# A change to a kernel

A Trainium2 kernel in raw Bass. Each change is traced through the code before it is run; then its result is given, and at the end why.

## The inputs

From the reference program:

~~~python
kernel_name = 'mk_macaron_d2_jaxref_r8_988ce7'
~~~

The reference program's inputs, by name, type and shape:

~~~text
L0_attn_x: float32 [4, 512, 128]
L0_attn_Wq: float32 [128, 128]
L0_attn_bq: float32 [128]
L0_attn_Wk: float32 [128, 128]
L0_attn_bk: float32 [128]
L0_attn_Wv: float32 [128, 128]
L0_attn_bv: float32 [128]
L0_attn_Wo: float32 [128, 128]
L0_attn_bo: float32 [128]
L0_attn_phase: float32 [16, 3]
L0_attn_threshold: float32 []
L0_attn_temperature: float32 []
L0_ffn_wqkv: float32 [2, 128, 1536]
L0_ffn_q_scale: float32 [2, 64]
L0_ffn_k_scale: float32 [2, 64]
L0_ffn_wo: float32 [2, 512, 128]
L0_ffn_ln_g: float32 [2, 128]
L0_ffn_ln_b: float32 [2, 128]
L0_ffn_w1: float32 [2, 128, 682]
L0_ffn_b1: float32 [2, 682]
L0_ffn_w2: float32 [2, 341, 128]
L0_ffn_b2: float32 [2, 128]
L1_attn_qkv_w: float32 [128, 384]
L1_attn_qkv_b: float32 [384]
L1_attn_qn_scale: float32 [8]
L1_attn_qn_bias: float32 [8]
L1_attn_kn_scale: float32 [8]
L1_attn_kn_bias: float32 [8]
L1_attn_ttt_gate: float32 [128, 512]
L1_attn_ttt_val: float32 [128, 512]
L1_attn_ttt_proj: float32 [512, 128]
L1_attn_proj_w: float32 [128, 128]
L1_attn_proj_b: float32 [128]
L1_ffn_ln_gamma: float32 [128]
L1_ffn_ln_beta: float32 [128]
L1_ffn_router_w: float32 [128, 8]
L1_ffn_gate_up_w: float32 [8, 128, 1024]
L1_ffn_down_w: float32 [8, 512, 128]
L1_ffn_shared_gate_up_w: float32 [128, 256]
L1_ffn_shared_down_w: float32 [128, 128]
~~~

## The kernel

This version passes the check below. Parts that the changes do not touch are left out, as marked.

~~~python
import numpy as np
import concourse.bass as bass
from concourse import mybir
from contextlib import ExitStack
F32 = mybir.dt.float32
BF16 = mybir.dt.bfloat16
F32R = mybir.dt.float32r
U32 = mybir.dt.uint32
I32 = mybir.dt.int32
ALU = mybir.AluOpType
ACT = mybir.ActivationFunctionType
AX = mybir.AxisListType
B, L, D = 4, 512, 128
P = 128
TPB = L // P
# ... lines 16 to 21 stand in the diff
NCH = INNER // P
UNITS = 2 * TPB
NH, HD = 16, 8
# ... lines 25 to 27 left out
A_SCALE = float(1.0 / np.sqrt(HD))
MASK_CLAMP = 40.0
MF = 6
E, F, FS = 8, 512, 128
# ... lines 32 to 35 left out
GRAD_SCALE = 2.0 / (B * L * D)
LS = 36
# ... lines 38 to 44 stand in the diff
C_BLK = C_TRI + E * E
C_TOK = C_BLK + NBLOCKS
C_N = C_TOK + 2 * B * TPB
def shape_constants():
    c = np.zeros((P, C_N), np.float32)
# ... lines 50 to 56 stand in the diff
    first = ok & ((r[:, None] >= WINDOW) | (j >= WINDOW))
    c[:, C_MASK:C_MASK + P] = np.where(first, 0.0, -1e30)
    c[:, C_MASK + P:C_MASK + 2 * P] = np.where(ok, 0.0, -1e30)
    c[:, C_BEFORE:C_BEFORE + P] = r[:, None] < r[None]
    c[:, C_RAMP:C_RAMP + E] = E - np.arange(E)
# ... lines 62 to 71 left out
def rotary_tables():
    half = np.arange(0, DH, 2, dtype=np.float32)
    inv = (np.float32(1.0) / np.float32(10000.0) ** (half / np.float32(DH))).astype(np.float32)
    t = np.arange(L, dtype=np.float32)
    fr = (t[:, None] * inv[None]).astype(np.float32).astype(np.float64)
# ... lines 77 to 87 stand in the diff
    return np.tile(t[None], (NH, 1, 1)).astype(np.float32)
START = 1
CARRY = 512
def at(n, per, k=0):
    return n * per + k
def reuse(n, per, k, depth):
    return at(n, per, k - depth + 1 if k >= depth else 0)
def build(nc, I, out, stop=None):
    ctx = ExitStack()
    with ctx:
# ... lines 98 to 108 left out
        def s(name):
            name = carried[name][0] if name in carried else name
            if name not in sems:
                sems[name] = ctx.enter_context(nc.semaphore(name))
            return sems[name]
        def sb(name, shape, dt=F32):
            return ctx.enter_context(nc.sbuf_tensor(name, shape, dt))
        PS = ctx.enter_context(nc.psum_tensor("PS", [P, 8, 512], F32))
# ... lines 117 to 121 left out
        xs_dram = [nc.dram_tensor(f"sorted_x{m}", (NBLOCKS * P, XW), F32).ap() for m in range(2)]
        ys_dram = nc.dram_tensor("expert_y", (2 * B * L + NBLOCKS * P, D), F32).ap()
# ... lines 124 to 130 stand in the diff
        route_b = sb("route_b", [P, 2 * P], BF16)
        ones_b, before_b = route_b[:, 0:P], route_b[:, P:2 * P]
        col = sb("col", [P, 8])
        c_eps, c_tiny, c_norm, c_1e6, c_one, c_zero, c_neg = (col[:, i:i + 1] for i in range(7))
        fcol = sb("fcol", [P, DEPTH, 16])
# ... lines 136 to 158 left out
        def carve(shape, dt=F32):
# ... lines 160 to 167 left out
                return a
# ... lines 169 to 177 stand in the diff
        stage_memory(big)
# ... lines 179 to 187 stand in the diff
        if stop:
# ... lines 189 to 220 left out
        def ln_scale(e, gamma, beta, dst, free=()):
# ... lines 222 to 227 left out
            v.tensor_scalar(dst, lnt[:], beta, None, ALU.add).then_inc(s("ln_done"), 1)
        def ln_dve(src, e, mean_bank, gamma, beta, dst, free=()):
            ln_centre(src, e, mean_bank)
            ln_scale(e, gamma, beta, dst, free)
        def product(pe, bank, weights, hi, lo, first=True, last=True):
            w_hi, w_lo = weights
            pe.matmul(bank, w_hi, hi, start=first, stop=False)
            pe.matmul(bank, w_hi, lo, start=False, stop=False)
            return pe.matmul(bank, w_lo, hi, start=False, stop=last)
# ... lines 237 to 248 stand in the diff
        gl = carve([3, L])
        assert taken[0] <= end
        taken[0] = end
        qs = carve([NCH, L])
        ks = carve([NCH, WINDOW + L])
        vs = carve([2, TPB, INNER])
# ... lines 255 to 257 left out
        nmax, psum_, pinv = (carve([2, 4]) for _ in range(3))
# ... lines 259 to 265 stand in the diff
        def e_input(f, b):
            return first_ln[f"ffn{f}"] + max(2 * b - 1, 0)
# ... lines 268 to 306 stand in the diff
                    product(pe, PS[:, 5 + i % 2, :], (h_hi[:, off:off + P], h_lo[:, off:off + P]), wqkv_hi[:, layer, 2 * INNER:],
# ... lines 308 to 328 stand in the diff
                pe.wait_ge(s("pT_ready"), START + at(N, UNITS, u))
                for t in range(TPB):
                    tr = pe.transpose(PS[:, 2, t * P:(t + 1) * P], pn[:, u % 2, t, :], ident)
                tr.then_inc(s("pT_done"), 1)
            def values(r, c):
# ... lines 334 to 337 left out
                pe.wait_ge(s("pT_ready"), START + at(N, UNITS, 2 * c + 2))
                pe.wait_ge(s("oT_ready"), START + at(N, NCH, c))
                for t in range(TPB):
                    for w in range(2):
                        for par in range(2):
                            u = 2 * c + par
                            mm = pe.matmul(PS[DH * par:DH * par + DH, 4, t * P + w * WINDOW:t * P + (w + 1) * WINDOW],
# ... lines 345 to 348 left out
            def attended(r):
                N, layer, b = of_row(f, r)
                pe.wait_ge(s("oT_ready"), START + at(N, NCH, NCH))
                pe.wait_ge(s("y_added"), START + N)
                for c in range(NCH):
                    mm = pe.matmul(PS[:, 3, :], wo[:, layer, c, :], oT[:, c, :], start=c == 0, stop=c == NCH - 1)
                mm.then_inc(s("wo_ready"), 1)
            def hidden_mean(r):
                pe.wait_ge(s("h2_ready"), START + at(of_row(f, r)[0], 2, 2))
# ... lines 358 to 360 left out
            def hidden_gates(r):
                N, layer, b = of_row(f, r)
                pe.wait_ge(s("ln_done"), START + e_hidden(f, r) + 1)
# ... lines 364 to 369 stand in the diff
            def hidden_linear(r):
                N, layer, b = of_row(f, r)
                for c, (o, n) in enumerate(HCH):
                    pe.wait_ge(s("gelu_ready"), START + at(N, 3, c + 1))
                    pe.matmul(PS[0:n, 5 + c, :], w1[:, layer, o:o + n], ln2[:], start=True, stop=True).then_inc(s("ffn_proj"), 1)
            def hidden_out(r, last_ln):
                N, layer, b = of_row(f, r)
                pe.wait_ge(s("ln_rstd_step"), START + at(last_ln, 2, 1))
                for c, (o, n) in enumerate(HCH):
                    pe.wait_ge(s("hid_ready"), START + at(N, 3, c + 1))
                    mm = pe.matmul(PS[:, 3, :], w2[0:n, layer, c, :], hid[0:n, c, :], start=c == 0, stop=c == 2)
                mm.then_inc(s("ffn_out"), 1)
            def row(r):
# ... lines 383 to 415 left out
                def proj(j):
                    if nx is not None:
                        project(nx, j)
                def total(j):
                    if nx is not None:
                        sums(nx, j)
# ... lines 422 to 452 stand in the diff
            pe.wait_ge(s("low_by_dve"), START + FFN_SPLITS * (f + 1))
# ... lines 454 to 461 left out
        def ffn_act(act, f):
            def entered(r):
                N, layer, b = of_row(f, r)
                if layer == 0:
# ... lines 466 to 468 left out
                act.wait_ge(s("v_proj"), START + at(N, 2 * TPB))
# ... lines 470 to 485 stand in the diff
                N = of_row(f, r)[0]
                if i == 0:
                    act.wait_ge(s("pv_done"), START + at(N, UNITS))
                act.wait_ge(s("v_proj"), START + at(N, 2 * TPB, i + 1))
                act.activation(vs[:, i // TPB, i % TPB, :], PS[:, 5, :], ACT.Copy).then_inc(s("v_act"), 1)
            def exponentials(r, u):
                N = of_row(f, r)[0]
                act.wait_ge(s("nmax_ready"), START + at(N, UNITS, u + 1))
                act.wait_ge(s("p_normed"), START + reuse(N, UNITS, u, 2))
# ... lines 495 to 497 left out
            def take_heads(r, c):
                N = of_row(f, r)[0]
                act.wait_ge(s("pv_done"), START + at(N, UNITS, 2 * c + 2))
                if c == 0:
                    act.wait_ge(s("wo_ready"), START + at(N, 1))
                act.activation(oT[:, c, :], PS[:, 4, :], ACT.Copy).then_inc(s("oT_ready"), 1)
            def hidden_input(r):
                N, layer, b = of_row(f, r)
                act.wait_ge(s("wo_added"), START + at(N, 1, 1))
# ... lines 507 to 513 stand in the diff
                                   bias=fcol[0:n, layer, 10 + c:11 + c]).then_inc(s("gelu_ready"), 1)
                act.preload_act_table_set("natural_log_exp_and_others")
            def row(r):
# ... lines 517 to 545 left out
                def square(j):
                    if nx is not None:
                        squares(nx, j)
                def norm(j):
                    if nx is not None:
# ... lines 551 to 586 stand in the diff
            for r in range(ROWS):
# ... lines 588 to 592 left out
        def ffn_dve(v, f):
            def entered(r):
                N, layer, b = of_row(f, r)
# ... lines 596 to 600 left out
                v.tensor_copy(h_hi[0:64, WINDOW:], y[0:64, b, :]).then_inc(s("h_ready"), 1)
                v.wait_ge(s("h_ready"), START + at(N, 4, 2))
                v.tensor_tensor(h_lo[0:64, WINDOW:], y[0:64, b, :], h_hi[0:64, WINDOW:].bitcast(F32),
                                ALU.subtract).then_inc(s("h_ready"), 1)
                v.tensor_tensor(h_lo[64:128, WINDOW + 1:WINDOW + L], y[64:128, b, 0:L - 1],
# ... lines 606 to 628 stand in the diff
                    v.wait_ge(s("pv_done"), START + at(N, UNITS))
                v.wait_ge(s("v_proj"), START + at(N, 2 * TPB, i + 1))
                v.tensor_copy(vs[:, i // TPB, i % TPB, :], PS[:, 6, :]).then_inc(s("v_dve"), 1)
            def maxima(r, u):
                N = of_row(f, r)[0]
                v.wait_ge(s("scores_ready"), START + at(N, UNITS, u + 1))
                v.wait_ge(s("p_exp"), START + at(N, TPB * UNITS, TPB * (u - 1) if u >= 2 else 0))
                v.tensor_reduce(nmax[:, u % 2, :], PS[:, u % 2, :].rearrange("p (a b) -> p a b", a=TPB), AX.X,
                                ALU.max, negate=True).then_inc(s("nmax_ready"), 1)
            def inverse(r, u):
                N = of_row(f, r)[0]
                v.wait_ge(s("p_exp"), START + at(N, TPB * UNITS, TPB * u + TPB))
                v.wait_ge(s("p_normed"), START + reuse(N, UNITS, u, 2))
                v.reciprocal(pinv[:, u % 2, :], psum_[:, u % 2, :]).then_inc(s("pinv_ready"), 1)
            def take_turned(r, u):
                N = of_row(f, r)[0]
                v.wait_ge(s("pT_done"), START + at(N, UNITS, u + 1))
                v.wait_ge(s("pv_done"), START + reuse(N, UNITS, u, 2))
                v.tensor_copy(pT[:, u % 2, :, :].rearrange("p a b -> p (a b)"), PS[:, 2, :]).then_inc(s("pT_ready"), 1)
            def attended(r):
                N, layer, b = of_row(f, r)
# ... lines 650 to 656 left out
            def hidden_scale(r):
                N, layer, b = of_row(f, r)
                ln_scale(e_hidden(f, r), fcol[:, layer, 4:5], fcol[:, layer, 5:6], ln2)
            def hidden(r):
                N, layer, b = of_row(f, r)
                for c, (o, n) in enumerate(HCH):
                    v.wait_ge(s("ffn_proj"), START + at(N, 6, 4 + c))
                    v.scalar_tensor_tensor(hid[0:n, c, :], PS[0:n, 5 + c, :], fcol[0:n, layer, 7 + c:8 + c],
                                           gl[0:n, c, :], ALU.add, ALU.mult).then_inc(s("hid_ready"), 1)
            def added(r):
                N, layer, b = of_row(f, r)
# ... lines 668 to 673 left out
            def row(r):
# ... lines 675 to 695 left out
                inverse(r, 2)
                inverse(r, 3)
                take_turned(r, 2)
                maxima(r, 4)
                maxima(r, 5)
# ... lines 701 to 710 stand in the diff
                inverse(r, 5)
                def rotated(j):
                    if nx is not None:
                        rotate(nx, j)
                def scale(j):
                    if nx is not None:
                        scaled(nx, j)
                rotated(0)
# ... lines 719 to 747 stand in the diff
                v.wait_ge(s("weights_high"), START + FFN_SPLITS * f + k + 1)
# ... lines 749 to 764 stand in the diff
            hidden_centre(r)
            hidden_scale(r)
            hidden(r)
            added(r)
        def ffn_pool(g, f):
            def rotated(r, j):
# ... lines 771 to 803 stand in the diff
                g.tensor_copy(h[:, 0:WINDOW + 1], zeros).then_inc(s("pads_zero"), 1)
            g.memset(ks[:, :, 0:WINDOW], 0.0).then_inc(s("pads_zero"), 1)
# ... lines 806 to 811 left out
        ang, turns, ang_f, sc = (carve([8]) for _ in range(4))
        turns_i = turns.bitcast(I32)
        phase = carve([8])
        def load_sync(sp):
            sp.dma_start(phase[0:NH, :], I["phase"]).then_inc(s("phase_loaded"), 16)
# ... lines 817 to 826 stand in the diff
            sp.wait_ge(s("mask_rows"), START + 2)
            sp.dma_start(mq_dram.rearrange("h f n -> h (f n)"), m_q[0:NH].rearrange("p a b -> p (a b)")).then_inc(s("mask_stored"), 16)
            sp.dma_start(mk_dram.rearrange("h f n -> h (f n)"), m_k[0:NH].rearrange("p a b -> p (a b)")).then_inc(s("mask_stored"), 16)
            for name, dst in (("sgu", sgu), ("sdn", sdn), ("rw", rw), ("mcol", mcol)):
                sp.dma_start(dst[:], I[name]).then_inc(s("late_loads"), 16)
            for name, dst in (("tqkv", tqkv), ("tcol", tcol), ("th_g", th_g), ("th_v", th_v), ("th_pT", th_pT),
                              ("th_p", th_p), ("tpw", tpw)):
                sp.dma_start(dst[:], I[name]).then_inc(s("late_loads"), 16)
        def load_experts(sp, m):
            sp.wait_ge(s("x_ready"), START + x_of("ttt" if m else "moe0"))
            for e in range(E):
                sp.dma_start(gu[:, e, :], I["gu"][:, e, :]).then_inc(s(f"experts{e // 4}_loaded"), 16)
                sp.dma_start(dn[:, e, :, :], I["dn"][:, e, :, :]).then_inc(s(f"experts{e // 4}_loaded"), 16)
        def load_dve(v):
            for i, val in enumerate((LN_EPS, 2.0 ** -60, 0.5 * LS * LN2, 1e-6, 1.0, 0.0, -0.5 * LS * LN2)):
# ... lines 842 to 848 stand in the diff
            for t in range(TPB):
# ... lines 850 to 859 stand in the diff
                steps[0] += 1
                ins.then_inc(s("mask_step"), 1)
                v.wait_ge(s("mask_step"), START + steps[0])
            h = slice(0, NH)
# ... lines 864 to 966 left out
            def square(b):
                c, q, r, t = ATT_LN[b % 2]
                act.wait_ge(s("ln_centred"), START + b + first_ln["attn"] + 1)
                act.activation(q[:], c[:], ACT.Square).then_inc(s("ln_squared"), 1)
# ... lines 971 to 1017 left out
            def scale(b):
                c, q, r, t = ATT_LN[b % 2]
                v.wait_ge(s("ln_rstd_step"), START + at(b + first_ln["attn"], 2, 2))
                if b >= 2:
                    v.wait_ge(s("a_proj"), START + 3 * (b - 1))
                v.tensor_tensor(xn[:, b % 2, :], c[:], r[:], ALU.mult).then_inc(s("ln_done"), 1)
                v.sem_inc(s("ln_scaled_done"), 1)
            def values(b):
                v.wait_ge(s("a_proj"), START + at(b, 3, 3))
                v.tensor_tensor(v_all[:, b * TPB:(b + 1) * TPB, :], PS[:, 3 * (b % 2) + 2, :].rearrange("p (a b) -> p a b", a=TPB),
                                bv_row[:].unsqueeze(1).broadcast_to([P, TPB, P]), ALU.add).then_inc(s("a_values"), 1)
# ... lines 1029 to 1052 left out
        OUT_ROWS = 32
# ... lines 1054 to 1178 left out
            def values(i, st):
                act.wait_ge(s("a_pv"), START + at(i, STEPS, st + 1))
                hp, b = st // B, st % B
                if b == 0:
                    act.wait_ge(s("o_stored%d" % hp), START + at(i, STORES))
                act.activation(o_sb[:, hp, b, :], PS[:, 6, 0:P], ACT.Copy).then_inc(s("o_copied"), 1)
# ... lines 1185 to 1247 left out
        NT = B * TPB
# ... lines 1249 to 1295 left out
        SH_HIDDEN = ((mh_hi, mh_lo), tuple(a.rearrange("p a b -> p (a b)") for a in (xh, xl)))
# ... lines 1297 to 1317 left out
                    v.tensor_tensor(lo, w, hi.bitcast(F32), ALU.subtract).then_inc(s("low_by_dve"), 1)
# ... lines 1319 to 1442 left out
            def square(b):
                c, q, r, t = LN_SETS[b % 2]
                act.wait_ge(s("ln_centred"), START + b + first_ln[f"moe{m}"] + 1)
                act.activation(q[:], c[:], ACT.Square).then_inc(s("ln_squared"), 1)
# ... lines 1447 to 1520 left out
            def scale(b):
                c, q, r, t = LN_SETS[b % 2]
                e = b + first_ln[f"moe{m}"]
                v.wait_ge(s("ln_rstd_step"), START + at(e, 2, 2))
                v.scalar_tensor_tensor(t[:], c[:], mcol[:, 0:1], r[:], ALU.mult, ALU.mult).then_inc(s("ln_scaled_done"), 1)
                v.wait_ge(s("ln_scaled_done"), START + e + 1)
                v.tensor_scalar(m_next[:, b, :], t[:], mcol[:, 1:2], None, ALU.add).then_inc(s("ln_done"), 1)
# ... lines 1528 to 1714 left out
        X = [carve([TH]) for _ in range(3)]
        XT = [carve([4, D]) for _ in range(3)]
# ... lines 1717 to 1725 left out
        T_SETS = ((t_xn, raw, rsq, rlog), (x_two, raw_two, rsq_two, rlog_two))
# ... lines 1727 to 1792 left out
            def square(b):
                c, q, r, t = T_LN[b % 2]
                act.wait_ge(s("ln_centred"), START + first + b + 1)
                act.activation(q, c, ACT.Square).then_inc(s("ln_squared"), 1)
# ... lines 1797 to 1808 left out
            def norm(b):
                c, n = at(b, 4), T_SETS[b % 2][3]
                act.wait_ge(s("t_sums"), CARRY + b + 1)
                act.wait_ge(s("t_scaled"), START + 2 * max(b - 1, 0))
                act.activation(n, PS[:, 3:5, :], ACT.Ln, bias=c_tiny, scale=2.0 ** LS).then_inc(s("t_norm_step"), 1)
                act.wait_ge(s("t_norm_step"), START + c + 1)
                act.activation(n, n, ACT.Exp, bias=c_neg, scale=0.5).then_inc(s("t_norm_step"), 1)
            def inverse(b):
                c, n = at(b, 4), T_SETS[b % 2][3]
                act.wait_ge(s("t_norm_step"), START + c + 2)
                act.activation(n, n, ACT.Ln, bias=c_1e6).then_inc(s("t_norm_step"), 1)
                act.wait_ge(s("t_norm_step"), START + c + 3)
                act.activation(n, n, ACT.Exp, scale=-1.0).then_inc(s("t_norm_step"), 1)
# ... lines 1822 to 1851 left out
            def scale(b):
                c, q, r, t = T_LN[b % 2]
                v.wait_ge(s("ln_rstd_step"), START + at(first + b, 2, 2))
                v.wait_ge(s("t_proj"), START + 3 * max(b - 1, 0))
                v.tensor_tensor(T_SETS[b % 2][0], c, r, ALU.mult).then_inc(s("ln_done"), 1)
                v.sem_inc(s("ln_scaled_done"), 1)
            def values(b):
                v.wait_ge(s("t_proj"), START + at(b, 3, 3))
                v.tensor_scalar(vT[:, b, :], PS[:, 2, :], tcol[:, 6:7], GRAD_SCALE, ALU.add, ALU.mult).then_inc(s("t_values"), 1)
# ... lines 1861 to 2109 left out
        def apply_pe(pe):
            pe.wait_ge(s("theta_ready"), START + 8)
            with pe.Fori(0, B) as b:
                def down(c):
# ... lines 2114 to 2116 left out
                    mm = pe.matmul(PS[:, 4, :], th_p[:, c, :], hT[:, c, :], start=c == 0, stop=c == 3)
# ... lines 2118 to 2138 left out
        def apply_dve(v):
            with v.Fori(0, B) as b:
# ... lines 2141 to 2147 left out
                v.scalar_tensor_tensor(xT[:, b, :], PS[:, 5, :], tcol[:, 7:8], xT[:, b, :], ALU.add, ALU.add).then_inc(s("x_ready"), 1)
# ... lines 2149 to 2151 left out
        def _(sp):
            load_sync(sp)
            fill_slots(sp)
# ... lines 2155 to 2161 stand in the diff
            for m in range(2):
                if f"moe{m}" in run:
# ... lines 2164 to 2166 left out
            sp.dma_start(out, xT[:]).then_inc(s("out_stored"), 16)
# ... lines 2168 to 2170 left out
        def _(pe):
# ... lines 2172 to 2192 left out
        def _(act):
# ... lines 2194 to 2211 left out
                    apply_act(act)
# ... lines 2213 to 2219 stand in the diff
                    v.wait_ge(s("x_ready"), START + x_of(st))
# ... lines 2221 to 2237 left out
        def _(g):
# ... lines 2239 to 2257 left out
def _layouts(i):
# ... lines 2259 to 2275 stand in the diff
    w2 = pad(g["L0_ffn_w2"].transpose(0, 2, 1), 3 * P).reshape(DEPTH, D, 3, P).transpose(3, 0, 2, 1)
    ac = np.zeros((P, 8), wqkv.dtype)
# ... lines 2278 to 2284 left out
    for n, v in enumerate([np.tile(g["L1_attn_" + k], NH) for k in ("qn_scale", "qn_bias", "kn_scale", "kn_bias")]
                          + list(g["L1_attn_qkv_b"].reshape(3, D)) + [g["L1_attn_proj_b"]]):
        tc[:, n] = v
    return {
# ... lines 2289 to 2295 stand in the diff
        "aw": f(np.stack([g["L0_attn_W" + k] for k in "qkvo"], 1)),
        "acol": ac, "bv_row": f(np.tile(g["L0_attn_bv"][None], (P, 1))),
        "gu": f(g["L1_ffn_gate_up_w"].transpose(1, 0, 2)),
        "dn": f(g["L1_ffn_down_w"].reshape(E, FCH, P, D).transpose(2, 0, 1, 3)),
# ... lines 2300 to 2316 left out
~~~

## The check

Each version is built for the chip and then run in the instruction-level simulator with its race detector on. The run must end, and the outputs must be finite and agree with the reference within bounds. A version can fail by a data race, a semaphore race, a deadlock, NaN or inf, wrong values, a read of memory that it has not written, or a refusal by the build. The simulator fills memory that was never written with NaN and refuses most reads of bytes that still belong to an earlier tile.

## Change 1, to the kernel above

~~~diff
--- before.py
+++ after.py
@@ -16,6 +16,8 @@
 LN_EPS = 1e-5
 DEPTH, HEADS, DH, WINDOW = 2, 8, 64, 64
 INNER = HEADS * DH
+HALF = DH // 2
+GROUP = P // HALF
 QK_SCALE = 8.0
 HID = 341
 HCH = [(0, 128), (128, 128), (256, HID - 256)]
@@ -38,7 +40,7 @@
 LN2 = float(np.log(2.0))
 NBLOCKS = B * L * 2 // P + E - 1
 XW = D + 1
-C_ID, C_ONES, C_BEFORE, C_BLK64, C_BLK8, C_MASK = 0, 128, 256, 384, 512, 640
+C_ID, C_ONES, C_BEFORE, C_BLK32, C_BLK8, C_MASK = 0, 128, 256, 384, 512, 640
 C_RAMP = 896
 C_FULL = C_RAMP + E
 C_TRI = C_FULL + 16
@@ -50,7 +52,7 @@
     r = np.arange(P)
     c[:, C_ID:C_ID + P] = np.eye(P)
     c[:, C_ONES:C_ONES + P] = 1.0
-    c[:, C_BLK64:C_BLK64 + P] = (r[:, None] // DH == r[None] // DH)
+    c[:, C_BLK32:C_BLK32 + P] = (r[:, None] // HALF == r[None] // HALF)
     c[:, C_BLK8:C_BLK8 + P] = (r[:, None] // HD == r[None] // HD)
     i, j = r[:, None] % WINDOW, r[None]
     ok = (j >= i) & (j <= i + WINDOW)
@@ -77,11 +79,9 @@
     base = (half + np.float32(0.4 * DH)) / np.float32(1.4 * DH)
     power = (t - L // 2) / np.float32(WINDOW // 2)
     sc = base[None].astype(np.float64) ** power[:, None].astype(np.float64)
-    two = lambda a: np.concatenate([a, a], 1).T
-    cos, sin, sc = two(np.cos(fr)), two(np.sin(fr)), two(sc)
-    sign = np.where(np.arange(DH) < DH // 2, -1.0, 1.0)[:, None]
-    tabs = [cos * sc * QK_SCALE, sign * sin * sc * QK_SCALE, cos / sc, sign * sin / sc]
-    return np.stack([np.tile(a, (2, 1)) for a in tabs], 1).astype(np.float32)
+    cos, sin, sc = np.cos(fr).T, np.sin(fr).T, sc.T
+    tabs = [cos * sc * QK_SCALE, sin * sc * QK_SCALE, cos / sc, sin / sc]
+    return np.stack([np.tile(a, (GROUP, 1)) for a in tabs], 1).astype(np.float32)
 def position_tables():
     pos = (np.arange(L, dtype=np.float32) / np.float32(L) * np.float32(2 * np.pi)).astype(np.float64)
     t = np.stack([np.sin(pos), np.cos(pos), np.sin(pos / 2), np.cos(pos / 2)])
@@ -124,7 +124,7 @@
         xT = sb("xT", [P, B, L])
         con = sb("con", [P, C_N])
         ident, ones = con[:, C_ID:C_ID + P], con[:, C_ONES:C_ONES + P]
-        blk64, blk8 = con[:, C_BLK64:C_BLK64 + P], con[:, C_BLK8:C_BLK8 + P]
+        blk32, blk8 = con[:, C_BLK32:C_BLK32 + P], con[:, C_BLK8:C_BLK8 + P]
         mean_w = sb("mean_w", [P, P])
         ident_b = sb("ident_b", [P, P], BF16)
         mask_b = sb("mask_b", [P, TPB, P], BF16)
@@ -169,9 +169,8 @@
             names = "abcd"[:len(shape)]
             return a.rearrange(f"p ({' '.join(names)}) -> p {' '.join(names)}", **dict(zip(names, shape)))
         stage_memory(big)
-        rot = carve([DEPTH, 4, L])
+        rot = carve([4, L])
         wqkv = carve([DEPTH, 3 * INNER])
-        wswap = carve([DEPTH, 2 * HEADS, 2, DH // 2])
         wo = carve([DEPTH, NCH, D])
         w1 = carve([DEPTH, 2 * HID])
         w2 = carve([DEPTH, 3, D])
@@ -179,9 +178,8 @@
         gu = carve([E, 2 * F])
         dn = carve([E, FCH, D])
         stage_memory(big_r)
-        carve([DEPTH, 4, L], F32R)
+        carve([4, L], F32R)
         wqkv_lo = carve([DEPTH, 3 * INNER], F32R)
-        wswap_lo = carve([DEPTH, 2 * HEADS, 2, DH // 2], F32R)
         stage_memory(big_r)
         gu_lo = carve([E, 2 * F], F32R)
         STAGES = ["load", "ffn0", "attn", "ffn1", "moe0", "ttt", "moe1"]
@@ -237,12 +235,14 @@
         stage_memory(arena_r)
         h_hi, h_lo = carve([WINDOW + L], F32R), carve([WINDOW + L], F32R)
         wqkv_hi = carve([DEPTH, 3 * INNER], F32R)
-        wswap_hi = carve([DEPTH, 2 * HEADS, 2, DH // 2], F32R)
         memory[0] = arena
         y = carve([B, L])
-        t_sq = carve([2, L])
+        t_sq = carve([2, 2, L])
+        t_sum = carve([2, L])
         start = taken[0]
-        t_cos, t_sin, t_rot, t_rn = (carve([2, L]) for _ in range(4))
+        t_prod = carve([2, 4, L])
+        t_rot = carve([2, 2, L])
+        t_rn = carve([2, L])
         end, taken[0] = taken[0], start
         hid = carve([3, L])
         taken[0] = end - 3 * L
@@ -259,7 +259,7 @@
         oT = carve([NCH, L])
         h2 = carve([L])
         ln2 = carve([L])
-        PIECES = 2 * NCH
+        PAIRS = 4
         ROWS = B * DEPTH
         def of_row(f, r):
             return B * DEPTH * f + r, r // B, r % B
@@ -268,39 +268,40 @@
         def e_hidden(f, r):
             return first_ln[f"ffn{f}"] + (2 * r + 2 if r < B - 1 else r + B)
         def ffn_weights():
-            return [(w[:, layer], hi[:, layer], lo[:, layer]) for layer in range(DEPTH)
-                    for w, hi, lo in ((wqkv, wqkv_hi, wqkv_lo), (wswap, wswap_hi, wswap_lo))]
-        FFN_SPLITS = 2 * DEPTH
-        def piece_bank(r, j):
+            return [(wqkv[:, layer], wqkv_hi[:, layer], wqkv_lo[:, layer]) for layer in range(DEPTH)]
+        FFN_SPLITS = DEPTH
+        def pair_bank(r, j):
             return 0 if r == 0 and j % 2 else 5
-        def piece_free(r, J, j):
+        def pair_free(r, J, j):
             return J - 1 if r == 0 and j else J
         def ffn_pe(pe, f):
             def project(r, j):
                 N, layer, b = of_row(f, r)
-                J = at(N, PIECES, j)
-                o = piece_bank(r, j)
+                J = at(N, PAIRS, j)
+                o = pair_bank(r, j)
                 if j == 0:
                     pe.wait_ge(s("h_ready"), START + at(N, 4, 4))
                     pe.wait_ge(s("v_act"), START + at(N, TPB))
                     pe.wait_ge(s("v_dve"), START + at(N, TPB))
                     pe.wait_ge(s("hid_ready"), START + at(N - 1 if r else N, 3))
-                pe.wait_ge(s("rot_products"), START + piece_free(r, J, j))
-                pe.wait_ge(s("qk_squared"), START + piece_free(r, J, j))
-                c = j // 2 + (NCH if j % 2 else 0)
+                pe.wait_ge(s("rot_products"), START + 4 * pair_free(r, J, j))
+                pe.wait_ge(s("qk_squared"), START + 2 * pair_free(r, J, j))
                 h = (h_hi[:, WINDOW:], h_lo[:, WINDOW:])
-                w = tuple(a[:, layer, c * P:(c + 1) * P] for a in (wqkv_hi, wqkv_lo))
-                product(pe, PS[:, o, :], w, *h).then_inc(s("proj"), 1)
-                w = tuple(a[:, layer, 2 * c:2 * c + 2, :, :].rearrange("p a b c -> p (a b c)") for a in (wswap_hi, wswap_lo))
-                product(pe, PS[:, o + 1, :], w, *h).then_inc(s("proj"), 1)
+                first = (j % 2) * INNER + (j // 2) * 2 * P
+                for half in range(2):
+                    c = slice(first + half * P, first + half * P + P)
+                    product(pe, PS[:, o + half, :], tuple(a[:, layer, c] for a in (wqkv_hi, wqkv_lo)), *h).then_inc(s("proj"), 1)
             def sums(r, j):
-                J = at(of_row(f, r)[0], PIECES, j)
-                pe.wait_ge(s("qk_squared"), START + J + 1)
-                pe.wait_ge(s("qk_log"), START + piece_free(r, J, j))
-                pe.matmul(PS[:, piece_bank(r, j) + 2, :], blk64, t_sq[:, j % 2, :], start=True, stop=True).then_inc(s("qk_sums"), 1)
+                J = at(of_row(f, r)[0], PAIRS, j)
+                pe.wait_ge(s("sq_summed"), START + J + 1)
+                pe.wait_ge(s("qk_log"), START + pair_free(r, J, j))
+                pe.matmul(PS[:, pair_bank(r, j) + 2, :], blk32, t_sum[:, j % 2, :], start=True, stop=True).then_inc(s("qk_sums"), 1)
             def project_values(r, *pieces):
                 N, layer, b = of_row(f, r)
                 for i in pieces:
+                    if i == 0:
+                        pe.wait_ge(s("rot_products"), START + at(N, 4 * PAIRS, 4 * PAIRS))
+                        pe.wait_ge(s("qk_squared"), START + at(N, 2 * PAIRS, 2 * PAIRS))
                     off = WINDOW + (i % TPB) * P if i < TPB else (i % TPB) * P
                     if i >= 2:
                         pe.wait_ge(s("v_act" if i % 2 == 0 else "v_dve"), START + at(N, TPB, i // 2))
@@ -308,21 +309,24 @@
                             wqkv_lo[:, layer, 2 * INNER:]).then_inc(s("v_proj"), 1)
             def scores(r, c):
                 N = of_row(f, r)[0]
-                if c == 0:
-                    pe.wait_ge(s("qk_scaled"), START + at(N, PIECES, PIECES))
+                if c % 2 == 0:
+                    pe.wait_ge(s("qk_scaled"), START + at(N, 2 * PAIRS, PAIRS if r and c == 0 else 2 * PAIRS))
                 pe.wait_ge(s("p_exp"), START + at(N, TPB * UNITS, TPB * 2 * c))
                 for par in range(2):
                     pe.matmul(PS[:, par, :], ident_b[:], mask_b[:].rearrange("p a b -> p (a b)"), start=True, stop=False,
                               skip_group_check=True)
                 for t in range(TPB):
-                    for w in range(2):
-                        a = t * P + w * WINDOW
-                        for par in range(2):
-                            h = slice(DH * par, DH * par + DH)
-                            mm = pe.matmul(PS[w * WINDOW:(w + 1) * WINDOW, par, t * P:(t + 1) * P], qs[h, c, a:a + WINDOW],
-                                           ks[h, c, a:a + 2 * WINDOW], start=False, stop=True, skip_group_check=True)
-                            if (t, w) == (TPB - 1, 1):
-                                mm.then_inc(s("scores_ready"), 1)
+                    for half in range(2):
+                        i = c // 2 * 2 + half
+                        for w in range(2):
+                            a = t * P + w * WINDOW
+                            for par in range(2):
+                                h = HALF * (2 * (c % 2) + par)
+                                h = slice(h, h + HALF)
+                                mm = pe.matmul(PS[w * WINDOW:(w + 1) * WINDOW, par, t * P:(t + 1) * P], qs[h, i, a:a + WINDOW],
+                                               ks[h, i, a:a + 2 * WINDOW], start=False, stop=half == 1, skip_group_check=True)
+                                if (t, half, w) == (TPB - 1, 1, 1):
+                                    mm.then_inc(s("scores_ready"), 1)
             def turned(r, u):
                 N = of_row(f, r)[0]
                 pe.wait_ge(s("p_normed"), START + at(N, UNITS, u + 1))
@@ -364,6 +368,7 @@
                 if r + 1 < ROWS:
                     pe.wait_ge(s("v_act"), START + at(N + 1, TPB, TPB))
                     pe.wait_ge(s("v_dve"), START + at(N + 1, TPB, TPB))
+                    pe.wait_ge(s("qk_log"), START + at(N + 1, PAIRS, PAIRS))
                 for c, (o, n) in enumerate(HCH):
                     pe.matmul(PS[0:n, 5 + c, :], w1[:, layer, HID + o:HID + o + n], ln2[:], start=True,
                               stop=True).then_inc(s("ffn_proj"), 1)
@@ -422,31 +427,23 @@
                 proj(0)
                 turned(r, 4)
                 scores(r, 3)
+                turned(r, 5)
+                total(0)
                 proj(1)
-                total(0)
-                turned(r, 5)
+                values(r, 2)
+                turned(r, 6)
+                total(1)
                 proj(2)
-                total(1)
-                values(r, 2)
+                turned(r, 7)
+                total(2)
+                values(r, 3)
                 proj(3)
-                total(2)
-                turned(r, 6)
-                proj(4)
                 total(3)
-                turned(r, 7)
-                proj(5)
-                total(4)
-                proj(6)
-                total(5)
-                values(r, 3)
-                proj(7)
-                total(6)
-                total(7)
                 attended(r)
             ln_pe(xT[:, 0, :], e_input(f, 0), 3, 3)
-            pe.wait_ge(s("low_by_dve"), START + FFN_SPLITS * f + 2)
-            for j in range(PIECES + 1):
-                if j < PIECES:
+            pe.wait_ge(s("low_by_dve"), START + FFN_SPLITS * f + 1)
+            for j in range(PAIRS + 1):
+                if j < PAIRS:
                     project(0, j)
                 if j:
                     sums(0, j - 1)
@@ -470,16 +467,17 @@
                 act.activation(h_hi[64:128, WINDOW + 1:WINDOW + L], y[64:128, b, 0:L - 1], ACT.Copy).then_inc(s("h_ready"), 1)
             def squares(r, j):
                 N = of_row(f, r)[0]
-                act.wait_ge(s("rot_cos"), START + at(N, PIECES, j + 1))
-                act.wait_ge(s("qk_sums"), START + reuse(N, PIECES, j, 2))
-                act.activation(t_sq[:, j % 2, :], PS[:, piece_bank(r, j), :], ACT.Square).then_inc(s("qk_squared"), 1)
+                act.wait_ge(s("sq_summed"), START + reuse(N, PAIRS, j, 2))
+                for half in range(2):
+                    act.wait_ge(s("proj"), START + at(N, 2 * PAIRS, 2 * j + half + 1))
+                    act.activation(t_sq[:, j % 2, half, :], PS[:, pair_bank(r, j) + half, :], ACT.Square).then_inc(s("qk_squared"), 1)
             def rnorm(r, j):
                 N = of_row(f, r)[0]
-                J = at(N, PIECES, j)
+                J = at(N, PAIRS, j)
                 act.wait_ge(s("qk_sums"), START + J + 1)
-                act.wait_ge(s("qk_rnorm"), START + reuse(N, PIECES, j, 2))
-                act.wait_ge(s("qk_scaled"), START + reuse(N, PIECES, j, 2))
-                act.activation(t_rn[:, j % 2, :], PS[:, piece_bank(r, j) + 2, :], ACT.Ln, bias=c_tiny, scale=2.0 ** LS).then_inc(s("qk_log"), 1)
+                act.wait_ge(s("qk_rnorm"), START + reuse(N, PAIRS, j, 2))
+                act.wait_ge(s("qk_scaled"), START + 2 * reuse(N, PAIRS, j, 2))
+                act.activation(t_rn[:, j % 2, :], PS[:, pair_bank(r, j) + 2, :], ACT.Ln, bias=c_tiny, scale=2.0 ** LS).then_inc(s("qk_log"), 1)
                 act.wait_ge(s("qk_log"), START + J + 1)
                 act.activation(t_rn[:, j % 2, :], t_rn[:, j % 2, :], ACT.Exp, bias=c_norm, scale=-0.5).then_inc(s("qk_rnorm"), 1)
             def take_values(r, i):
@@ -507,7 +505,7 @@
                 act.activation(h2[64:128, 1:L], y[64:128, b, 0:L - 1], ACT.Copy).then_inc(s("h2_ready"), 1)
             def gelu(r):
                 N, layer, b = of_row(f, r)
-                act.wait_ge(s("qk_scaled"), START + at(min(N + 2, B * DEPTH * (f + 1)), PIECES))
+                act.wait_ge(s("qk_scaled"), START + at(min(N + 2, B * DEPTH * (f + 1)), 2 * PAIRS))
                 for c, (o, n) in enumerate(HCH):
                     act.wait_ge(s("ffn_proj"), START + at(N, 6, c + 1))
                     act.activation(gl[0:n, c, :], PS[0:n, 5 + c, :], ACT.Gelu,
@@ -551,36 +549,28 @@
                         rnorm(nx, j)
                 square(0)
                 exponentials(r, 6)
-                square(1)
                 norm(0)
                 exponentials(r, 7)
+                square(1)
+                take_heads(r, 2)
+                norm(1)
                 square(2)
-                norm(1)
-                take_heads(r, 2)
+                norm(2)
+                take_heads(r, 3)
                 square(3)
-                norm(2)
-                square(4)
                 norm(3)
-                square(5)
-                norm(4)
-                square(6)
-                norm(5)
-                take_heads(r, 3)
-                square(7)
-                norm(6)
-                norm(7)
             act.preload_act_table_set("natural_log_exp_and_others")
             if f:
-                act.wait_ge(s("ffn_loaded"), START + 80)
+                act.wait_ge(s("ffn_loaded"), START + 64)
             weights = ffn_weights()
-            for w, hi, _ in weights[:2]:
+            for w, hi, _ in weights[:1]:
                 act.activation(hi, w, ACT.Copy).then_inc(s("weights_high"), 1)
             ln_act(e_input(f, 0), 3)
             entered(0)
-            for w, hi, _ in weights[2:]:
+            for w, hi, _ in weights[1:]:
                 act.activation(hi, w, ACT.Copy).then_inc(s("weights_high"), 1)
-            for j in range(PIECES + 1):
-                if j < PIECES:
+            for j in range(PAIRS + 1):
+                if j < PAIRS:
                     squares(0, j)
                 if j:
                     rnorm(0, j - 1)
@@ -606,23 +596,25 @@
                                 h_hi[64:128, WINDOW + 1:WINDOW + L].bitcast(F32), ALU.subtract).then_inc(s("h_ready"), 1)
             def rotate(r, j):
                 N, layer, b = of_row(f, r)
-                tab = 2 * (j % 2)
-                v.wait_ge(s("qk_rotated"), START + reuse(N, PIECES, j, 2))
-                v.wait_ge(s("proj"), START + at(N, 2 * PIECES, 2 * j + 1))
-                v.tensor_tensor(t_cos[:, j % 2, :], PS[:, piece_bank(r, j), :], rot[:, layer, tab, :], ALU.mult).then_inc(s("rot_cos"), 1)
-                v.wait_ge(s("proj"), START + at(N, 2 * PIECES, 2 * j + 2))
-                v.tensor_tensor(t_sin[:, j % 2, :], PS[:, piece_bank(r, j) + 1, :], rot[:, layer, tab + 1, :],
-                                ALU.mult).then_inc(s("rot_products"), 1)
+                kind = 2 * (j % 2)
+                v.wait_ge(s("qk_rotated"), START + 2 * reuse(N, PAIRS, j, 2))
+                for half in range(2):
+                    v.wait_ge(s("proj"), START + at(N, 2 * PAIRS, 2 * j + half + 1))
+                    for i in range(2):
+                        v.scalar_tensor_tensor(t_prod[:, j % 2, 2 * half + i, :], PS[:, pair_bank(r, j) + half, :],
+                                               fcol[:, layer, kind + half:kind + half + 1], rot[:, kind + (i + half) % 2, :],
+                                               ALU.mult, ALU.mult).then_inc(s("rot_products"), 1)
             def scaled(r, j):
                 N = of_row(f, r)[0]
-                J, c = at(N, PIECES, j), j // 2
-                v.wait_ge(s("qk_rotated"), START + J + 1)
+                J, c = at(N, PAIRS, j), j // 2
                 v.wait_ge(s("qk_rnorm"), START + J + 1)
                 if r:
-                    v.wait_ge(s("scores_ready"), START + at(N, UNITS, 2 * c + 2 - UNITS))
-                dst = qs[:, c, :] if j % 2 == 0 else ks[:, c, WINDOW:]
-                v.scalar_tensor_tensor(dst, t_rn[:, j % 2, :], 1e12, t_rot[:, j % 2, :], ALU.min,
-                                       ALU.mult).then_inc(s("qk_scaled"), 1)
+                    v.wait_ge(s("scores_ready"), START + at(N, UNITS, GROUP * c + GROUP - UNITS))
+                for half in range(2):
+                    v.wait_ge(s("qk_rotated"), START + 2 * J + half + 1)
+                    dst = ks[:, 2 * c + half, WINDOW:] if j % 2 else qs[:, 2 * c + half, :]
+                    v.scalar_tensor_tensor(dst, t_rn[:, j % 2, :], 1e12, t_rot[:, j % 2, half, :], ALU.min,
+                                           ALU.mult).then_inc(s("qk_scaled"), 1)
             def take_values(r, i):
                 N = of_row(f, r)[0]
                 if i == 1:
@@ -701,10 +693,10 @@
                 take_turned(r, 3)
                 if b_in is not None:
                     ln_scale(e_input(f, b_in), c_one, c_zero, y[:, b_in, :])
+                if p is not None:
+                    hidden(p)
                 if nx is not None:
                     entered(nx)
-                if p is not None:
-                    hidden(p)
                 inverse(r, 4)
                 if p is not None:
                     added(p)
@@ -719,29 +711,21 @@
                 take_turned(r, 4)
                 maxima(r, 6)
                 maxima(r, 7)
+                take_turned(r, 5)
+                inverse(r, 6)
+                scale(0)
                 rotated(1)
-                take_turned(r, 5)
-                scale(0)
-                inverse(r, 6)
+                inverse(r, 7)
+                take_turned(r, 6)
+                scale(1)
                 rotated(2)
-                scale(1)
-                inverse(r, 7)
+                take_turned(r, 7)
+                scale(2)
                 rotated(3)
-                take_turned(r, 6)
-                scale(2)
-                rotated(4)
-                take_turned(r, 7)
                 scale(3)
-                rotated(5)
-                scale(4)
-                rotated(6)
-                scale(5)
-                rotated(7)
-                scale(6)
-                scale(7)
                 attended(r)
             if f:
-                v.wait_ge(s("ffn_loaded"), START + 80)
+                v.wait_ge(s("ffn_loaded"), START + 64)
             weights = ffn_weights()
             def low(k):
                 w, hi, lo = weights[k]
@@ -749,16 +733,14 @@
                 v.tensor_tensor(lo, w, hi.bitcast(F32), ALU.subtract).then_inc(s("low_by_dve"), 1)
             ln_centre(xT[:, 0, :], e_input(f, 0), 3)
             low(0)
-            low(1)
             ln_scale(e_input(f, 0), c_one, c_zero, y[:, 0, :])
             entered(0)
-            for j in range(PIECES + 1):
-                if j < PIECES:
+            for j in range(PAIRS + 1):
+                if j < PAIRS:
                     rotate(0, j)
                 if j:
                     scaled(0, j - 1)
-            low(2)
-            low(3)
+            low(1)
             for r in range(ROWS):
                 row(r)
             r = ROWS - 1
@@ -771,33 +753,37 @@
                 if r == ROWS:
                     return
                 N = of_row(f, r)[0]
-                g.wait_ge(s("rot_cos"), START + at(N, PIECES, j + 1))
-                g.wait_ge(s("rot_products"), START + at(N, PIECES, j + 1))
-                g.wait_ge(s("qk_scaled"), START + reuse(N, PIECES, j, 2))
-                g.tensor_tensor(t_rot[:, j % 2, :], t_cos[:, j % 2, :], t_sin[:, j % 2, :], ALU.add).then_inc(s("qk_rotated"), 1)
+                J = at(N, PAIRS, j)
+                g.wait_ge(s("qk_squared"), START + 2 * J + 2)
+                g.wait_ge(s("qk_sums"), START + reuse(N, PAIRS, j, 2))
+                g.tensor_tensor(t_sum[:, j % 2, :], t_sq[:, j % 2, 0, :], t_sq[:, j % 2, 1, :], ALU.add).then_inc(s("sq_summed"), 1)
+                g.wait_ge(s("qk_scaled"), START + 2 * reuse(N, PAIRS, j, 2))
+                g.wait_ge(s("rot_products"), START + 4 * J + 3)
+                g.tensor_tensor(t_rot[:, j % 2, 0, :], t_prod[:, j % 2, 0, :], t_prod[:, j % 2, 2, :], ALU.subtract).then_inc(s("qk_rotated"), 1)
+                g.wait_ge(s("rot_products"), START + 4 * J + 4)
+                g.tensor_tensor(t_rot[:, j % 2, 1, :], t_prod[:, j % 2, 1, :], t_prod[:, j % 2, 3, :], ALU.add).then_inc(s("qk_rotated"), 1)
             def normalised(r, u):
                 N = of_row(f, r)[0]
                 g.wait_ge(s("pinv_ready"), START + at(N, UNITS, u + 1))
                 g.wait_ge(s("pT_done"), START + reuse(N, UNITS, u, 2))
                 g.tensor_tensor(pn[:, u % 2, :, :], pr[:, u % 2, :, :],
                                 pinv[:, u % 2, :].unsqueeze(2).broadcast_to([P, TPB, P]), ALU.mult).then_inc(s("p_normed"), 1)
-            for j in range(PIECES):
+            for j in range(PAIRS):
                 rotated(0, j)
             for r in range(ROWS):
                 for u in range(6):
                     normalised(r, u)
                 rotated(r + 1, 0)
+                normalised(r, 6)
                 rotated(r + 1, 1)
-                normalised(r, 6)
+                normalised(r, 7)
                 rotated(r + 1, 2)
-                normalised(r, 7)
-                for j in range(3, PIECES):
-                    rotated(r + 1, j)
+                rotated(r + 1, 3)
         def ffn_zero_pads(g, f):
             g.wait_ge(s("x_ready"), START + x_of(f"ffn{f}"))
             if f == 0:
                 g.wait_ge(s("mask_stored"), START + 32)
-            zeros = t_sq[:, 0, 0:WINDOW + 1]
+            zeros = t_sq[:, 0, 0, 0:WINDOW + 1]
             g.memset(zeros, 0.0).then_inc(s("pads_zero"), 1)
             g.wait_ge(s("pads_zero"), START + 5 * f + 1)
             for h in (h_hi, h_lo):
@@ -817,10 +803,8 @@
             sp.dma_start(pos[0:NH, :, :], I["pos"]).then_inc(s("phase_loaded"), 16)
             for name, dst in (("acol", acol), ("aw", aw), ("bv_row", bv_row)):
                 sp.dma_start(dst[:], I[name]).then_inc(s("attn_loaded"), 16)
-            for name, dst in (("xT", xT[:]), ("con", con[:]), ("fcol", fcol[:]), ("wqkv", wqkv), ("wswap", wswap)):
+            for name, dst in (("xT", xT[:]), ("con", con[:]), ("fcol", fcol[:]), ("wqkv", wqkv), ("rot", rot)):
                 sp.dma_start(dst, I[name]).then_inc(s("first_loads"), 16)
-            for layer in range(DEPTH):
-                sp.dma_start(rot[:, layer, :, :], I["rot"]).then_inc(s("first_loads"), 16)
             sp.dma_start(wo, I["wo"]).then_inc(s("ffn_loaded"), 16)
             sp.dma_start(w1, I["w1"]).then_inc(s("ffn_loaded"), 16)
             sp.dma_start(w2, I["w2"]).then_inc(s("ffn_loaded"), 16)
@@ -842,7 +826,7 @@
                 v.memset(col[:, i:i + 1], val).then_inc(s("columns"), 1)
             mask_factors(v)
             v.wait_ge(s("columns"), START + 7)
-            v.wait_ge(s("first_loads"), START + 112)
+            v.wait_ge(s("first_loads"), START + 80)
             v.tensor_scalar(mean_w[:], ones, 1.0 / D, None, ALU.mult).then_inc(s("consts"), 1)
             v.tensor_copy(ident_b[:], ident).then_inc(s("consts"), 1)
             m = con[:, C_MASK:C_MASK + 2 * P].rearrange("p (a b) -> p a b", a=2)
@@ -850,10 +834,6 @@
                 v.tensor_copy(mask_b[:, t, :], m[:, 1 if t else 0, :]).then_inc(s("consts"), 1)
             v.tensor_copy(route_b[:], con[:, C_ONES:C_ONES + 2 * P]).then_inc(s("consts"), 1)
             v.tensor_copy(col[:, 7:8], c_one).then_inc(s("x_ready"), B)
-            for layer in range(DEPTH):
-                for i in range(4):
-                    v.tensor_scalar(rot[:, layer, i, :], rot[:, layer, i, :], fcol[:, layer, i:i + 1], None,
-                                    ALU.mult).then_inc(s("rot_scaled"), 1)
         def mask_factors(v):
             steps = [0]
             def then(ins):
@@ -2155,7 +2135,6 @@
             if "ffn1" in run:
                 sp.wait_ge(s("x_ready"), START + x_of("attn"))
                 sp.dma_start(wqkv, I["wqkv"]).then_inc(s("ffn_loaded"), 16)
-                sp.dma_start(wswap, I["wswap"]).then_inc(s("ffn_loaded"), 16)
             if "attn" in run:
                 attn_proj_sync(sp)
                 attn_sync(sp)
@@ -2213,7 +2192,6 @@
         @block.vector
         def _(v):
             load_dve(v)
-            v.wait_ge(s("rot_scaled"), START + 8)
             for st in run:
                 if st[:3] == "ffn":
                     f = int(st[3])
@@ -2259,17 +2237,18 @@
     f = lambda a: np.ascontiguousarray(np.asarray(a))
     cols = lambda *v: f(np.stack(v, -1))
     two = lambda a: np.concatenate([a, a], -1)
-    swap = lambda a: np.concatenate([a[..., DH // 2:], a[..., :DH // 2]], -1)
+    four = lambda a: np.concatenate([a] * GROUP, -1)
     g = {k: np.asarray(v) for k, v in i.items()}
     wqkv = g["L0_ffn_wqkv"]
-    qk = wqkv[:, :, :2 * INNER].reshape(DEPTH, D, 2 * HEADS, 2, DH // 2)[:, :, :, ::-1]
+    qk = wqkv[:, :, :2 * INNER].reshape(DEPTH, D, 2, HEADS // GROUP, GROUP, 2, HALF).transpose(0, 1, 2, 3, 5, 4, 6)
+    wqkv = np.concatenate([qk.reshape(DEPTH, D, 2 * INNER), wqkv[:, :, 2 * INNER:]], -1)
     w2 = np.zeros((3 * P,), wqkv.dtype)
     pad = lambda a, n: np.concatenate([a, np.zeros(a.shape[:-1] + (n - a.shape[-1],), a.dtype)], -1)
     b1 = g["L0_ffn_b1"]
     b1a, b1g = (pad(b, 3 * P).reshape(DEPTH, 3, P) for b in (b1[:, :HID], b1[:, HID:]))
     qs, ks = g["L0_ffn_q_scale"], g["L0_ffn_k_scale"]
     fc = np.zeros((P, DEPTH, 16), wqkv.dtype)
-    vecs = [two(qs), two(swap(qs)), two(ks), two(swap(ks)), g["L0_ffn_ln_g"], g["L0_ffn_ln_b"], g["L0_ffn_b2"]]
+    vecs = [four(a[..., i:i + HALF]) for a in (qs, ks) for i in (0, HALF)] + [g["L0_ffn_ln_g"], g["L0_ffn_ln_b"], g["L0_ffn_b2"]]
     vecs += [b1a[:, c] for c in range(3)] + [b1g[:, c] for c in range(3)]
     for n, v in enumerate(vecs):
         fc[:, :, n] = v.T
@@ -2289,7 +2268,6 @@
         "xT": f(g["L0_attn_x"].transpose(2, 0, 1)),
         "con": shape_constants(), "rot": rotary_tables(), "pos": position_tables(), "phase": ph,
         "wqkv": f(wqkv.transpose(1, 0, 2)),
-        "wswap": f(qk.transpose(1, 0, 2, 3, 4)),
         "wo": f(g["L0_ffn_wo"].reshape(DEPTH, NCH, P, D).transpose(2, 0, 1, 3)),
         "w1": f(g["L0_ffn_w1"].transpose(1, 0, 2)),
         "w2": f(w2), "fcol": fc,
~~~

### Trace

1. The diff in order.
 - Constants: HALF=32, GROUP=4, and `C_BLK32` in place of `C_BLK64`. Rotary tables stay [128,4,L].
 - `big`/`big_r`: `rot` shrinks to [4,L], and `wswap` and `wswap_lo` go.
 - Arena: `wswap_hi` goes, `t_sq` grows to [2,2,L], `t_sum` is new, `t_prod` [2,4,L] replaces `t_cos`/`t_sin`, `t_rot` becomes [2,2,L], and `hid`/`gl` overlay them.
 - PE: four pairs per row in banks 5,6 (sums 7), or 0,1 (sums 2) for odd pairs of row 0. Scores run with K=32 in two accumulated halves. There is a new `qk_log` wait in the gates and a new order in `row`.
 - Act: `squares` waits on `proj` instead of `rot_cos`.
 - DVE: four products per pair, two scales per pair, `hidden(p)` before `entered(nx)`, and `rot_scaled` removed.
 - Pool: `sq_summed` and two `qk_rotated` per pair.
 - Loads: 80 for `first_loads`, 64 for `ffn_loaded`. Host layouts change.

2. Is the head layout right? The host reshapes to (kind, group 2, head 4, half 2, 32) and transposes to kind, group, half, head, 32. `first = (j % 2) * INNER + (j // 2) * 2 * P` plus `half * P` selects one half of four heads. For c=3, par=1, scores read partitions 96..127 of i=2 and 3, which is head 7. For c=0, par=0 they read partitions 0..31 of i=0 and 1, head 0. The two halves sum to the 64-wide dot product. This agrees.

3. Is the rotation right? With half 0, i=0,1 the tables are cos, sin, so `t_prod` 0,1 = x1·cos, x1·sin. With half 1, `(i + half) % 2` gives sin, cos, so `t_prod` 2,3 = x2·sin, x2·cos. Pool forms 0−2 and 1+3. The scale columns `kind + half` match the new `vecs` order (q0, q1, k0, k1), and each scale is applied before rotation, as the old swapped scale did. The norm adds both squared halves and sums over 32 partitions with `blk32`: 64 elements. Values agree.

4. Load counts. Five first loads give 80. For ffn1, wo, w1, w2 and wqkv give 64. `rot` is now read unscaled, by DVE, after its own wait on `first_loads`, so dropping `rot_scaled` loses nothing. `wqkv` and `wqkv_lo` both skip [4,L] and stay aligned. Split counts are DEPTH=2: PE starts at +1 with layer 0 ready, and later waits for `FFN_SPLITS * (f + 1)`.

5. Arena. The persistent part is unchanged: −2048 for `wswap_hi`, +1024 for `t_sq`, +1024 for `t_sum`. The overlaid block grows from 4096 to 7168 floats, 12 KiB per partition. The arena size stands in left-out lines, so no total can be formed. `hid` (1536 floats) covers `t_prod[0,0..2]`. `gl` covers the last 1536: `t_rot[1,1]` and `t_rn`.

6. Can `hid` meet `t_prod` unordered? `hidden(p)` in row r follows all `scaled(r, j)`, each of which waited `qk_rotated` to 2J+2, so Pool has finished reading. The next `rotate(nx, 0)` comes after `added(p)`, whose waits are partly left out. PE's `project(nx, 0)` also follows its own use of earlier data. For `gl`, Act waits `qk_scaled` for 2·PAIRS=8 per row up to N+2, which ends the reads of `t_rn` and `t_rot`. The next writer of `t_rn` waits `qk_sums`, which follows PE's `hid_ready` wait. No fault appears there.

7. PE reuse waits. For r>0, pair J waits 4J `rot_products` and 2J `qk_squared`, so banks 5 and 6 are free; `sums` waits `qk_log` J for bank 7. In row 0, pair 2 waits for one finished pair, pair 0, the last user of bank 5. `project_values` at i=0 waits 16 products and 8 squares. `scores(r, 0)` for r>0 waits four scales, which are q and k of group 0; c=2 waits all eight. `scaled` for c=0 waits four score units of the previous row, c=1 all eight. These close.

8. Score matmuls: for each c, bank `par` gets one row tile only, 0/32 for even c and 64/96 for odd c, and the mask matmul sets the bits before both halves add. Starts at 0/32/64/96 are legal positions. No two row tiles share a bank within a unit, and the next unit waits `p_exp`.

9. Is there a cycle? Middle row:
 - PE: proj0, turned4, scores3, turned5, total0.
 - Act: square0, exponentials6, norm0, exponentials7, square1.
 - Pool: rotated0, normalised6, rotated1, normalised7.
 - DVE: rotated0, take_turned4, maxima6 and 7, take_turned5, inverse6, scale0, rotated1.
 total0 needs square0 and Pool's sum, both reachable. scale0 needs norm0, and proj1 needs products 0..3. values2 needs take_turned5, and turned7 needs normalised7, which follows rotated1, whose inputs come from square1 and DVE rotated1. values3 needs take_turned7, after DVE rotated2 on proj2. All are reached; there is no deadlock. The prologue also runs: squares(0,2) needs `sq_summed` 1.

10. The removed wait. Formerly Act `squares` waited `rot_cos` at J+1, so DVE had finished reading `PS[:, piece_bank(r, j), :]` before Act read it, and DVE then moved on to bank +1. Now Act waits only `act.wait_ge(s("proj"), START + at(N, 2 * PAIRS, 2 * j + half + 1))` and reads `PS[:, pair_bank(r, j) + half, :]`. DVE `rotate` waits on the same `proj` value and reads the same bank twice. For r=0, j=0, half=0 both are released by `proj` = START+1 and both read bank 5, all four quadrants. Half 1 repeats this in bank 6.

11. Does another line order them? Act's other wait, `sq_summed` with depth 2, concerns pair j−2. DVE's `qk_rotated` wait concerns pair j−2 too. Pool's `t_sum` comes after Act's squares but gates only `qk_rotated`, which DVE needs later. `project` waits for both readers, which orders PE after them, not the readers with each other. So nothing orders the pair, in any of the 4 pairs of any row.

12. Is read against read harmless? The Trainium skill's PSUM page says ScalarE and VectorE on one bank and quadrant at once raise a collision, reads against reads included, with mostly wrong data. The other printed pairs avoid it: values use banks 5 and 6 apart, and exponentials wait `nmax_ready` after the maxima. Left-out lines cannot add a wait inside `squares` or `rotate`, both printed in full.

13. Weighing: layout, counts, overlays and progress close. The open risks are the arena size, which is left out, and whether the detector counts two reads of one bank. The unordered ScalarE and VectorE reads of banks 5/6 (and 0/1 in row 0) are met in the first pair of ffn0. The forecast is a PSUM bank conflict; a pass remains possible if only accesses with a write are compared.

Verdict before the run: it fails with a data race (chance of passing: 42 in 100).

### Result

The version failed with a data race.

~~~text
PsumBankConflict: PSUM bank conflict (core 0): Activation READ(PS) and the earlier DVE READ(PS) both use PSUM bank 5, partitions 0-31, and nothing orders them: the earlier instruction is DVE instruction #61 and engine Activation is only synchronized with DVE instructions through #59.
Prior Instruction I-18240 : DVE TensorScalarPtr out=[dt.float32@arena_set+9856:[[31300, 128], [1, 512]]] in=[dt.float32@PS_set+2560:[[4096, 128], [1, 512]], dt.float32@fcol_set:[[32, 128], [1, 1]], dt.float32@big_set+512:[[12400, 128], [1, 512]]] op0=AluOpType.mult reverse0=False op1=AluOpType.mult reverse1=False apply_transpose=False is_tensor_scalar_addr=False is_scalar_tensor_tensor=True is_tensor_tensor_scan=False negate_second_output=False  update:S[rot_products]++1
Current Instruction I-14323 : ACT Activation wait:S[proj]>=2 out=[dt.float32@arena_set+6272:[[31300, 128], [1, 512]]] in=[dt.float32@PS_set+2560:[[4096, 128], [1, 512]], 0, 1, 0] func=ActivationFunctionType.Square  update:S[qk_squared]++1
  F
~~~

## Trying a fix

Steps 10 to 12 found it: Activation's `Square`, released by `proj` >= 2, and DVE instruction #61, the second product of pair 0, half 0, both read bank 5, while Activation is synchronized only through #59. A repair can order each half's square after both of its products.

~~~diff
--- before.py
+++ after.py
@@ -470,5 +470,5 @@
                 act.wait_ge(s("sq_summed"), START + reuse(N, PAIRS, j, 2))
                 for half in range(2):
-                    act.wait_ge(s("proj"), START + at(N, 2 * PAIRS, 2 * j + half + 1))
+                    act.wait_ge(s("rot_products"), START + at(N, 4 * PAIRS, 4 * j + 2 * half + 2))
                     act.activation(t_sq[:, j % 2, half, :], PS[:, pair_bank(r, j) + half, :], ACT.Square).then_inc(s("qk_squared"), 1)
             def rnorm(r, j):
~~~

The count 4j + 2 * half + 2 covers both products of the half, and DVE's own `proj` wait carries the matmul order on to Activation. `rotate` needs only `proj` and pair j-2, and each square stands after the norm that the preceding scale needs, so no cycle forms. PE waits for both readers before refilling a bank. Risks remain in left-out lines: the overlays of `big` and the arena, and wait values elsewhere. Chance of passing: 83 in 100.

The patched version passed the check.

The pass confirms that waiting for `rot_products` through both products of a half cures the fault and lets the pipeline run to its end; the patched version was not run on a chip. The overlays and wait counts held in the simulator. The patch gives up squaring a half before or during its own products. ScalarE can still square half 0 while VectorE multiplies half 1, in another bank.

## Why change 1 failed

The PSUM page of the Trainium skill gives the deciding rule: two engines on one bank and quadrant collide, reads against reads included. Before the change, the `rot_cos` wait in `squares` put the Square after VectorE's read of that bank. By that page, overlapping reads on a chip raise `PSUM_COLLISION` and mostly return wrong data. No chip run is shown.

The trace in hindsight. The forecast was right. Step 10 decided it: it found the removed `rot_cos` wait and the shared release at `proj` = START+1. Step 11 ruled out `sq_summed` and `qk_rotated`, and step 12 applied the read-against-read rule. Step 11's words that `t_sum` "gates only `qk_rotated`" are too narrow: its increment of `sq_summed` also gates PE's `sums`, and through the norm VectorE's `scaled`. Both `scaled` of a pair and VectorE's waits for that pair's `qk_rotated` come after its products, so the conclusion stands. The result settles step 13's doubt whether "the detector counts two reads of one bank": it does. The arena size, left open in steps 5 and 13 because its lines are left out, did not stop the build, since the simulator ran. Step 6 rested partly on left-out waits in `added`. Its overlay reasoning, and the progress argument of step 9, are not contradicted by the pass of the patched version.

To carry over. When a change replaces a wait on one reader's progress with a wait on the producer, check whether ScalarE and VectorE can now read the same PSUM bank and quadrant together; reads alone conflict.
